# A change to a kernel

A Trainium2 kernel in raw Bass. Each change is traced through the code before it is run; then its result is given, and at the end why.

## The inputs

The reference program's inputs, by name, type and shape:

~~~text
x: float32 [8, 128, 512]
itok_B_0_7: int32 [8]
condB_scale: float32 [8]
itok_Bx4096x4096_0_255: int32 [8, 512, 512]
condB_wscale: float32 [8]
itok_Bx4096_0_255: int32 [8, 512]
condB_bscale: float32 [8]
_lenS: int32 [8]
L0_cond_W: float32 [512, 512]
L0_cond_Wr: float32 [8, 512]
L0_cond_A: float32 [8, 16, 512]
L0_cond_B: float32 [8, 512, 16]
L1_cond_weight: float32 [512, 512]
L1_cond_bias: float32 [512]
~~~

## The kernel

This version passes the check below.

~~~python
import concourse.bass as bass
from concourse import mybir
from contextlib import ExitStack
P = 128
BATCH = 8
SEQ = 128
D = 512
E = 8
R = 16
NW = 8
TOP_K = 2
LANG_BIAS = 5.0
SCALING = 2.0
KC = D // P
TOK = BATCH * SEQ
HALVES = 2
TH = TOK // HALVES
TILES = TOK // P
TPH = TILES // HALVES
ER = E * R
AG = ER + E
XW = 2 * D + AG
PAIRS = KC // 2
PD = 2 * D
QUADS = NW // 2
WQ_PIECES = PAIRS * QUADS
WQ_SLOTS = 6
SF = 3 * NW + KC
WARM = 7
XW = 2 * D + AG
def cond_resid_kernel(nc, xw_t, x1_t, be_t, w1_t, wq_t, small_t, out_t):
    fp32 = mybir.dt.float32
    f32r = mybir.dt.float32r
    bf16 = mybir.dt.bfloat16
    i32 = mybir.dt.int32
    u32 = mybir.dt.uint32
    ALU = mybir.AluOpType
    ACT = mybir.ActivationFunctionType
    AX = mybir.AxisListType
    ctx = ExitStack()
    with ctx:
        def sb(name, shape, dt=fp32):
            return ctx.enter_context(nc.sbuf_tensor(name, shape, dt))
        def sem(name):
            return ctx.enter_context(nc.semaphore(name))
        xw = sb("xw", [P, KC, XW])
        w0 = xw[:, :, 0:D]
        x0 = xw[:, :, D:2 * D]
        ag = xw[:, :, 2 * D:XW]
        x1 = sb("x1", [P, KC, TH])
        be = sb("be", [P, D])
        act_hi = sb("act_hi", [P, 3, KC, TH], f32r)
        act_lo = sb("act_lo", [P, 3, KC, TH], f32r)
        Y_SLOT = [2, 0]
        w0_hi = sb("w0_hi", [P, KC, D], f32r)
        w0_lo = sb("w0_lo", [P, KC, D], f32r)
        be_hi = sb("be_hi", [P, D], f32r)
        be_lo = sb("be_lo", [P, D], f32r)
        w1 = sb("w1", [P, PAIRS, PD])
        w1_hi = sb("w1_hi", [P, PAIRS, PD], f32r)
        w1_lo = sb("w1_lo", [P, PAIRS, PD], f32r)
        wq = sb("wq", [P, WQ_SLOTS, 2, PD], i32)
        hx = sb("hx", [P, TILES, AG])
        hg = sb("hg", [P, TILES, ER])
        hgT_hi = sb("hgT_hi", [P, HALVES, TH], f32r)
        hgT_lo = sb("hgT_lo", [P, HALVES, TH], f32r)
        small = sb("small", [P, SF + 2 * NW + KC * NW])
        sf = small[:, 0:SF]
        scale, wscale, bscale = (sf[:, i * NW:(i + 1) * NW] for i in range(3))
        bias_o = sf[:, 3 * NW:3 * NW + KC]
        si = small[:, SF:].bitcast(i32)
        expert = si[:, 0:NW]
        sif = sb("sif", [P, 2 * NW + KC * NW])
        wcoef = sb("wcoef", [P, NW])
        bcoef = sb("bcoef", [P, NW])
        slen = sb("slen", [P, NW])
        shift = slen[:, 0:1]
        bprod = sb("bprod", [P, KC, NW])
        bsum = sb("bsum", [P, KC])
        b1 = sb("b1", [P, KC])
        lane = sb("lane", [P, TOP_K, E])
        lbias = sb("lbias", [P, TILES, E])
        lg = sb("lg", [P, TILES, E])
        top = sb("top", [P, TILES, 8])
        topi = sb("topi", [P, TILES, 8], u32)
        gap = sb("gap", [P, TILES])
        wts = sb("wts", [P, TILES, TOP_K])
        hot = sb("hot", [P, TILES, TOP_K, E])
        gates = sb("gates", [P, TILES, E])
        ident = sb("ident", [P, P])
        zeros = sb("zeros", [P, TH], bf16)
        tab = sb("tab", [P, 1])
        bank = [ctx.enter_context(nc.psum_tensor(f"bank{i}", [P, TH], fp32)) for i in range(8)]
        L0_BANK = [[0, 1, 2, 3], [4, 5, 6, 0]]
        H_BANK = [4 + n % 4 for n in range(TILES)]
        T_BANK = 7
        L1_BANK = [[1, 2, 3, 7], [4, 5, 6]]
        LAST_BANK = [0, 1]
        LAST_PIECE = HALVES * KC - 1
        OUT_PIECES = [(n // KC, n % KC, slice(0, TH)) for n in range(LAST_PIECE)]
        OUT_PIECES += [(HALVES - 1, KC - 1, slice(c, c + TH // 2)) for c in (0, TH // 2)]
        w0k0_in = sem("w0k0_in")
        x0k0_in = sem("x0k0_in")
        xw_in = [sem(f"xw_in{k}") for k in range(KC)]
        be_in = sem("be_in")
        x1_in = [sem(f"x1_in{j}") for j in range(2)]
        w1_in = [sem(f"w1_in{q}") for q in range(PAIRS)]
        wq_in = [sem(f"wq_in{j}") for j in range(WQ_PIECES)]
        small_in = sem("small_in")
        out_stored = sem("out_stored")
        x_hi = sem("x_hi")
        sif_s = sem("sif_s")
        w0_hi_s = sem("w0_hi_s")
        be_hi_s = sem("be_hi_s")
        w1_shifted = sem("w1_shifted")
        w1_hi_s = sem("w1_hi_s")
        hx_out = sem("hx_out")
        wts_s = sem("wts_s")
        hgT_hi_s = sem("hgT_hi_s")
        y_hi = sem("y_hi")
        out_s = sem("out_s")
        zeros_s = sem("zeros_s")
        w0_first_hi = sem("w0_first_hi")
        w0_lo_s = sem("w0_lo_s")
        x_lo = sem("x_lo")
        be_lo_s = sem("be_lo_s")
        gap_s = sem("gap_s")
        hg_s = sem("hg_s")
        hgT_lo_s = sem("hgT_lo_s")
        y_lo = sem("y_lo")
        dw = [sem(f"dw{k}") for k in range(KC)]
        w1_lo1_s = sem("w1_lo1_s")
        dve_step = sem("dve_step")
        lane_s = sem("lane_s")
        ident0 = sem("ident0")
        ident_s = sem("ident_s")
        w0_diag = sem("w0_diag")
        wcoef_s = sem("wcoef_s")
        shift_s = sem("shift_s")
        b1_s = sem("b1_s")
        ident1_s = sem("ident1_s")
        pool_step = sem("pool_step")
        w1_lo0_s = sem("w1_lo0_s")
        tile_mm = sem("tile_mm")
        l0_mm = sem("l0_mm")
        hgT_mm = sem("hgT_mm")
        l1_mm = sem("l1_mm")
        def x_of(h, k):
            return x0[:, k, :] if h == 0 else x1[:, k, :]
        block = ctx.enter_context(nc.Block())
        @block.sync
        def _(sp):
            def load_wq(j):
                if j >= WQ_SLOTS:
                    for k in range(2):
                        sp.wait_ge(dw[k], 2 * (j - WQ_SLOTS + 1))
                q, d = j // QUADS, 2 * (j % QUADS)
                sp.dma_start(wq[:, j % WQ_SLOTS, :, :], wq_t[:, q, d:d + 2, :]).then_inc(wq_in[j], 16)
            sp.dma_start(xw[:, 0, D:XW], xw_t[:, 0, D:XW]).then_inc(x0k0_in, 16)
            sp.dma_start(xw[:, 0, 0:D], xw_t[:, 0, 0:D]).then_inc(w0k0_in, 16)
            for k in range(1, KC):
                sp.dma_start(xw[:, k, :], xw_t[:, k, :]).then_inc(xw_in[k], 16)
            sp.dma_start(small[:, :], small_t).then_inc(small_in, 16)
            for j in range(2):
                sp.dma_start(x1[:, 2 * j:2 * j + 2, :], x1_t[:, 2 * j:2 * j + 2, :]).then_inc(x1_in[j], 16)
            for q in range(PAIRS):
                sp.dma_start(w1[:, q, :], w1_t[:, q, :]).then_inc(w1_in[q], 16)
                for j in range(q * QUADS, (q + 1) * QUADS):
                    load_wq(j)
                    if j == 1:
                        sp.dma_start(be[:, :], be_t).then_inc(be_in, 16)
            for n, (h, o, c) in enumerate(OUT_PIECES):
                sp.wait_ge(out_s, n + 1)
                sp.dma_start(out_t[:, h, o, c], xw[:, o, h * D + c.start:h * D + c.stop]).then_inc(out_stored, 16)
            sp.wait_ge(out_stored, 16 * len(OUT_PIECES))
        @block.gpsimd
        def _(pool):
            steps = [0]
            def link(ins):
                steps[0] += 1
                ins.then_inc(pool_step, 1)
                pool.wait_ge(pool_step, steps[0])
            def constants():
                pool.wait_ge(small_in, 16)
                nc.gpsimd.tensor_tensor(wcoef[:, :], scale, wscale, ALU.mult).then_inc(wcoef_s, 1)
                nc.gpsimd.tensor_tensor(bcoef[:, :], scale, bscale, ALU.mult)
                pool.wait_ge(sif_s, 1)
                link(nc.gpsimd.tensor_tensor(slen[:, :], scale, sif[:, NW:2 * NW], ALU.mult))
                n = NW // 2
                while n:
                    ins = nc.gpsimd.tensor_tensor(slen[:, 0:n], slen[:, 0:n], slen[:, n:2 * n], ALU.add)
                    link(ins) if n > 1 else ins.then_inc(shift_s, 1)
                    n //= 2
                link(nc.gpsimd.tensor_tensor(bprod[:, :, :], bcoef[:, :].unsqueeze(1).to_broadcast([P, KC, NW]),
                                             sif[:, 2 * NW:].rearrange("p (k i) -> p k i", k=KC), ALU.mult))
                n = NW // 2
                while n:
                    link(nc.gpsimd.tensor_tensor(bprod[:, :, 0:n], bprod[:, :, 0:n], bprod[:, :, n:2 * n], ALU.add))
                    n //= 2
                link(nc.gpsimd.tensor_tensor(bsum[:, :], bprod[:, :, 0:1].rearrange("p k i -> p (k i)"), bias_o, ALU.add))
                nc.gpsimd.tensor_tensor(b1[:, :], bsum[:, :], shift.to_broadcast([P, KC]), ALU.add).then_inc(b1_s, 1)
            nc.gpsimd.memset(ident[:, :], 0.0).then_inc(ident0, 1)
            nc.gpsimd.iota(lane[:, :, :], pattern=[[0, TOP_K], [1, E]], base=0, channel_multiplier=0,
                           allow_small_or_imprecise_dtypes=True).then_inc(lane_s, 1)
            pool.wait_ge(ident0, 1)
            nc.gpsimd.affine_select(out=ident[:, :], in_=ident[:, :], compare_op=ALU.not_equal, fill=1.0,
                                    base=0, pattern=[[-1, P]], channel_multiplier=1).then_inc(ident_s, 1)
            pool.wait_ge(ident_s, 1)
            for k in range(1, KC):
                pool.wait_ge(xw_in[k], 16)
                dg = w0[:, k, k * P:(k + 1) * P]
                nc.gpsimd.tensor_tensor(dg, dg, ident[:, :], ALU.add).then_inc(w0_diag, 1)
            pool.wait_ge(lane_s, 1)
            constants()
            for k in range(2):
                c = slice(k * D, (k + 1) * D)
                pool.wait_ge(w1_hi_s, k + 1)
                nc.gpsimd.tensor_tensor(w1_lo[:, 0, c], w1[:, 0, c], w1_hi[:, 0, c].bitcast(fp32),
                                        ALU.subtract).then_inc(w1_lo0_s, 1)
            pool.wait_ge(dw[2], 3)
            pool.wait_ge(dw[3], 1)
            for k in range(2, KC):
                c = (k % 2) * D + k * P
                nc.gpsimd.tensor_tensor(w1[:, 1, c:c + P], w1[:, 1, c:c + P], ident[:, :],
                                        ALU.add).then_inc(ident1_s, 1)
        @block.scalar
        def _(act):
            act.wait_ge(zeros_s, 1)
            nc.scalar.activation(tab[:, :], zeros[:, 0:1], ACT.Sigmoid)
            def split_x(h, k):
                nc.scalar.copy(act_hi[:, h, k, :], x_of(h, k)).then_inc(x_hi, 1)
            def add_shift(q):
                act.wait_ge(w1_in[q], 16)
                nc.scalar.activation(w1[:, q, :], w1[:, q, :], ACT.Identity,
                                     bias=shift).then_inc(w1_shifted, 1)
            def evacuate(n):
                act.wait_ge(tile_mm, n + 1)
                nc.scalar.copy(hx[:, n, :], bank[H_BANK[n]][:, 0:AG]).then_inc(hx_out, 1)
            def split_hgT(h):
                act.wait_ge(hgT_mm, h + 1)
                nc.scalar.copy(hgT_hi[:, h, :], bank[T_BANK][:, :]).then_inc(hgT_hi_s, 1)
            def split_y(n):
                h, m = n // KC, n % KC
                act.wait_ge(l0_mm, n + 1)
                nc.scalar.copy(act_hi[:, Y_SLOT[h], m, :], bank[L0_BANK[h][m]][:, :]).then_inc(y_hi, 1)
            def split_w1(k):
                act.wait_ge(dw[k], NW)
                nc.scalar.copy(w1_hi[:, k // 2, (k % 2) * D:(k % 2 + 1) * D],
                               w1[:, k // 2, (k % 2) * D:(k % 2 + 1) * D]).then_inc(w1_hi_s, 1)
            act.wait_ge(x0k0_in, 16)
            split_x(0, 0)
            for k in range(1, KC):
                act.wait_ge(xw_in[k], 16)
                split_x(0, k)
                act.wait_ge(w0_diag, k)
                nc.scalar.copy(w0_hi[:, k, :], w0[:, k, :]).then_inc(w0_hi_s, 1)
            act.wait_ge(small_in, 16)
            nc.scalar.copy(sif[:, :], si[:, :]).then_inc(sif_s, 1)
            for k in range(KC):
                act.wait_ge(x1_in[k // 2], 16)
                split_x(1, k)
            act.wait_ge(shift_s, 1)
            add_shift(0)
            for n in range(TILES):
                evacuate(n)
            act.wait_ge(gap_s, 1)
            for j, sign in ((0, -1.0), (1, 1.0)):
                nc.scalar.activation(wts[:, :, j], gap[:, :], ACT.Sigmoid, scale=sign).then_inc(wts_s, 1)
            act.wait_ge(be_in, 16)
            nc.scalar.copy(be_hi[:, :], be[:, :]).then_inc(be_hi_s, 1)
            add_shift(1)
            split_hgT(0)
            split_y(0)
            split_w1(0)
            split_y(1)
            split_w1(1)
            split_y(2)
            split_y(3)
            split_hgT(1)
            for n in range(KC, 2 * KC):
                split_y(n)
            split_w1(2)
            split_w1(3)
            act.wait_ge(b1_s, 1)
            for n, (h, o, c) in enumerate(OUT_PIECES):
                act.wait_ge(l1_mm, n + 1)
                b = L1_BANK[h][o] if n < LAST_PIECE else LAST_BANK[n - LAST_PIECE]
                nc.scalar.activation(xw[:, o, h * D + c.start:h * D + c.stop], bank[b][:, 0:c.stop - c.start], ACT.Identity,
                                     bias=b1[:, o:o + 1]).then_inc(out_s, 1)
        @block.vector
        def _(dve):
            steps = [0]
            def link(ins):
                steps[0] += 1
                ins.then_inc(dve_step, 1)
                dve.wait_ge(dve_step, steps[0])
            def x_low(h, k):
                dve.wait_ge(x_hi, KC * h + k + 1)
                nc.vector.tensor_tensor(act_lo[:, h, k, :], x_of(h, k), act_hi[:, h, k, :].bitcast(fp32),
                                        ALU.subtract).then_inc(x_lo, 1)
            def w0_low(k):
                nc.vector.tensor_tensor(w0_lo[:, k, :], w0[:, k, :], w0_hi[:, k, :].bitcast(fp32),
                                        ALU.subtract).then_inc(w0_lo_s, 1)
            def w0_rows(k):
                x_low(0, k)
                dve.wait_ge(w0_hi_s, k)
                w0_low(k)
            def language_bias():
                dve.wait_ge(small_in, 16)
                dve.wait_ge(lane_s, 1)
                link(nc.vector.tensor_tensor(lbias[:, :, :], lane[:, 0, :].unsqueeze(1).to_broadcast([P, TILES, E]),
                                             expert.unsqueeze(2).to_broadcast([P, TILES, E]), ALU.is_equal))
                link(nc.vector.tensor_scalar(lbias[:, :, :], lbias[:, :, :], LANG_BIAS, None, ALU.mult))
            def add_identity0():
                dve.wait_ge(w1_shifted, 1)
                for j in range(2):
                    c = j * D + j * P
                    last = nc.vector.tensor_tensor(w1[:, 0, c:c + P], w1[:, 0, c:c + P], ident[:, :], ALU.add)
                link(last)
            def add_delta(k, i):
                q, j = k // 2, (k // 2) * QUADS + i // 2
                c = slice((k % 2) * D, (k % 2 + 1) * D)
                dve.wait_ge(wq_in[j], 16)
                if i:
                    dve.wait_ge(dw[k], i)
                nc.vector.scalar_tensor_tensor(w1[:, q, c], wq[:, j % WQ_SLOTS, i % 2, c], wcoef[:, i:i + 1],
                                               w1[:, q, c], ALU.mult, ALU.add).then_inc(dw[k], 1)
            def add_pair(q, i):
                add_delta(2 * q, i)
                add_delta(2 * q + 1, i)
            def route():
                dve.wait_ge(hx_out, TILES)
                link(nc.vector.tensor_tensor(lg[:, :, :], hx[:, :, ER:AG], lbias[:, :, :], ALU.add))
                for n in range(TILES):
                    last = nc.vector.max(top[:, n, :], lg[:, n, :])
                link(last)
                nc.vector.tensor_tensor(gap[:, :], top[:, :, 1], top[:, :, 0], ALU.subtract).then_inc(gap_s, 1)
                for n in range(TILES):
                    last = nc.vector.max_index(topi[:, n, :], top[:, n, :], lg[:, n, :])
                link(last)
                link(nc.vector.tensor_tensor(
                    hot[:, :, :, :], lane[:, :, :].unsqueeze(1).to_broadcast([P, TILES, TOP_K, E]),
                    topi[:, :, 0:TOP_K].unsqueeze(3).to_broadcast([P, TILES, TOP_K, E]), ALU.is_equal))
                dve.wait_ge(wts_s, TOP_K)
                link(nc.vector.scalar_tensor_tensor(
                    hot[:, :, :, :].rearrange("p t j e -> p (t j) e"),
                    hot[:, :, :, :].rearrange("p t j e -> p (t j) e"), SCALING,
                    wts[:, :, :].rearrange("p t j -> p (t j)").unsqueeze(2).to_broadcast([P, TILES * TOP_K, E]),
                    ALU.mult, ALU.mult))
                link(nc.vector.tensor_tensor(gates[:, :, :], hot[:, :, 0, :], hot[:, :, 1, :], ALU.add))
                for h in range(HALVES):
                    gate(h)
            def gate(h):
                ts = slice(h * TPH, (h + 1) * TPH)
                h4 = hg[:, ts, :].rearrange("p t (e r) -> p t e r", e=E)
                hx4 = hx[:, ts, 0:ER].rearrange("p t (e r) -> p t e r", e=E)
                nc.vector.tensor_tensor(h4, hx4, gates[:, ts, :].unsqueeze(3).to_broadcast([P, TPH, E, R]),
                                        ALU.mult).then_inc(hg_s, 1)
            def hgT_low(h):
                dve.wait_ge(hgT_hi_s, h + 1)
                nc.vector.tensor_tensor(hgT_lo[:, h, :], bank[T_BANK][:, :], hgT_hi[:, h, :].bitcast(fp32),
                                        ALU.subtract).then_inc(hgT_lo_s, 1)
            def y_low(n):
                h, m = n // KC, n % KC
                dve.wait_ge(y_hi, n + 1)
                nc.vector.tensor_tensor(act_lo[:, Y_SLOT[h], m, :], bank[L0_BANK[h][m]][:, :],
                                        act_hi[:, Y_SLOT[h], m, :].bitcast(fp32), ALU.subtract).then_inc(y_lo, 1)
            def w1_low(k):
                q, c = k // 2, slice((k % 2) * D, (k % 2 + 1) * D)
                dve.wait_ge(w1_hi_s, k + 1)
                nc.vector.tensor_tensor(w1_lo[:, q, c], w1[:, q, c], w1_hi[:, q, c].bitcast(fp32),
                                        ALU.subtract).then_inc(w1_lo1_s, 1)
            nc.vector.memset(zeros[:, :], 0.0).then_inc(zeros_s, 1)
            x_low(0, 0)
            dve.wait_ge(w0k0_in, 16)
            nc.vector.tensor_copy(w0_hi[:, 0, P:D], w0[:, 0, P:D]).then_inc(w0_first_hi, 1)
            dve.wait_ge(ident_s, 1)
            link(nc.vector.tensor_tensor(w0[:, 0, 0:P], w0[:, 0, 0:P], ident[:, :], ALU.add))
            nc.vector.tensor_copy(w0_hi[:, 0, 0:P], w0[:, 0, 0:P]).then_inc(w0_first_hi, 1)
            dve.wait_ge(w0_first_hi, 2)
            w0_low(0)
            w0_rows(1)
            w0_rows(2)
            w0_rows(3)
            language_bias()
            for k in range(KC):
                x_low(1, k)
            add_identity0()
            dve.wait_ge(wcoef_s, 1)
            for i in range(3):
                add_pair(0, i)
            route()
            for i in range(3, 5):
                add_pair(0, i)
            dve.wait_ge(be_hi_s, 1)
            nc.vector.tensor_tensor(be_lo[:, :], be[:, :], be_hi[:, :].bitcast(fp32), ALU.subtract).then_inc(be_lo_s, 1)
            hgT_low(0)
            for i in range(5, NW):
                add_pair(0, i)
            for n in range(KC):
                y_low(n)
            hgT_low(1)
            dve.wait_ge(w1_shifted, PAIRS)
            add_delta(2, 0)
            add_delta(2, 1)
            add_delta(3, 0)
            add_delta(2, 2)
            for n in range(KC, 2 * KC):
                y_low(n)
            dve.wait_ge(ident1_s, 2)
            for i in range(1, NW - 2):
                add_delta(3, i)
                add_delta(2, i + 2)
            add_delta(3, NW - 2)
            w1_low(2)
            add_delta(3, NW - 1)
            w1_low(3)
        @block.tensor
        def _(pe):
            def mm3(dst, w_hi, w_lo, a_hi, a_lo, first, last):
                nc.tensor.matmul(dst, w_hi, a_hi, start=first, stop=False)
                nc.tensor.matmul(dst, w_hi, a_lo, start=False, stop=False)
                return nc.tensor.matmul(dst, w_lo, a_hi, start=False, stop=last)
            def l0_step(h, m, k):
                mm3(bank[L0_BANK[h][m]][:, :], w0_hi[:, k, m * P:(m + 1) * P], w0_lo[:, k, m * P:(m + 1) * P],
                    act_hi[:, h, k, :], act_lo[:, h, k, :], k == 0, False)
            def l0_rows(k):
                pe.wait_ge(x_hi, k + 1)
                if k:
                    pe.wait_ge(w0_hi_s, k)
                for m in range(1, KC + 1):
                    if k == 0:
                        pe.wait_ge(w0_first_hi, 1 + m // KC)
                    l0_product(w0_hi, act_hi, m % KC, k)
                pe.wait_ge(x_lo, k + 1)
                for m in range(KC):
                    l0_product(w0_hi, act_lo, m, k)
                pe.wait_ge(w0_lo_s, k + 1)
                for m in range(KC):
                    l0_product(w0_lo, act_hi, m, k)
            def l0_product(w, a, m, k):
                nc.tensor.matmul(bank[L0_BANK[0][m]][:, :], w[:, k, m * P:(m + 1) * P], a[:, 0, k, :],
                                 start=k == 0 and w is w0_hi and a is act_hi, stop=False)
            def lora_step(h, m):
                mm3(bank[L0_BANK[h][m]][:, :], be_hi[:, m * P:(m + 1) * P], be_lo[:, m * P:(m + 1) * P],
                    hgT_hi[:, h, :], hgT_lo[:, h, :], False, True).then_inc(l0_mm, 1)
            def expert(n, k):
                h, c = n // TPH, (n % TPH) * P
                return nc.tensor.matmul(bank[H_BANK[n]][:, 0:AG], x_of(h, k)[:, c:c + P], ag[:, k, :],
                                        start=k == 0, stop=k == KC - 1)
            def expert_rows(k):
                pe.wait_ge(xw_in[k] if k else x0k0_in, 16)
                for n in range(TPH):
                    last = expert(n, k)
                    if k == KC - 1:
                        last.then_inc(tile_mm, 1)
            def experts(n):
                pe.wait_ge(hx_out, n - 3)
                for k in range(KC):
                    last = expert(n, k)
                last.then_inc(tile_mm, 1)
            def transpose_hg(h):
                pe.wait_ge(hg_s, h + 1)
                for j in range(TPH):
                    last = nc.tensor.transpose(bank[T_BANK][:, j * P:(j + 1) * P], hg[:, h * TPH + j, :], ident[:, :])
                last.then_inc(hgT_mm, 1)
            def l1_step(b, h, o, k, c=slice(0, TH)):
                s, w = Y_SLOT[h], (k % 2) * D + o * P
                return mm3(bank[b][:, 0:c.stop - c.start], w1_hi[:, k // 2, w:w + P], w1_lo[:, k // 2, w:w + P],
                           act_hi[:, s, k, c], act_lo[:, s, k, c], k == 0, k == KC - 1)
            pe.wait_ge(zeros_s, 1)
            for _ in range(WARM):
                nc.tensor.matmul(bank[T_BANK][:, :], zeros[:, 0:P], zeros[:, :], start=True, stop=True)
            for k in range(KC - 1):
                expert_rows(k)
                l0_rows(k)
            expert_rows(KC - 1)
            for j in range(2):
                pe.wait_ge(x1_in[j], 16)
            for n in range(TPH, TILES):
                experts(n)
            l0_rows(KC - 1)
            pe.wait_ge(hx_out, 5)
            pe.wait_ge(x_lo, 2 * KC)
            for k in range(KC):
                l0_step(1, 0, k)
            pe.wait_ge(hx_out, 6)
            for k in range(KC):
                l0_step(1, 1, k)
            pe.wait_ge(hx_out, TILES)
            pe.wait_ge(ident_s, 1)
            transpose_hg(0)
            for k in range(KC):
                l0_step(1, 2, k)
            pe.wait_ge(be_lo_s, 1)
            pe.wait_ge(hgT_lo_s, 1)
            for m in range(KC):
                lora_step(0, m)
            transpose_hg(1)
            pe.wait_ge(y_lo, 1)
            for k in range(KC):
                l0_step(1, KC - 1, k)
            pe.wait_ge(hgT_lo_s, 2)
            for m in range(KC):
                lora_step(1, m)
            pe.wait_ge(y_lo, KC)
            for k in range(2):
                pe.wait_ge(w1_lo0_s, k + 1)
                for o in range(KC):
                    l1_step(L1_BANK[0][o], 0, o, k)
            for o in range(KC - 1):
                pe.wait_ge(y_lo, KC + max(o + 1, 2))
                for k in range(2):
                    l1_step(L1_BANK[1][o], 1, o, k)
            pe.wait_ge(y_lo, 2 * KC)
            for k in range(2):
                l1_step(LAST_BANK[0], 1, KC - 1, k, OUT_PIECES[LAST_PIECE][2])
            pe.wait_ge(w1_lo1_s, 1)
            for o in range(KC):
                l1_step(L1_BANK[0][o], 0, o, 2)
            pe.wait_ge(w1_lo1_s, 2)
            for o in range(KC):
                l1_step(L1_BANK[0][o], 0, o, 3).then_inc(l1_mm, 1)
            for o in range(KC - 1):
                l1_step(L1_BANK[1][o], 1, o, 2)
                l1_step(L1_BANK[1][o], 1, o, 3).then_inc(l1_mm, 1)
            pe.wait_ge(out_s, 1)
            for n in range(2):
                for k in range(2 if n == 0 else 0, KC):
                    last = l1_step(LAST_BANK[n], 1, KC - 1, k, OUT_PIECES[LAST_PIECE + n][2])
                last.then_inc(l1_mm, 1)
def kernel(x, itok_B_0_7, condB_scale, itok_Bx4096x4096_0_255, condB_wscale, itok_Bx4096_0_255, condB_bscale,
           _lenS, L0_cond_W, L0_cond_Wr, L0_cond_A, L0_cond_B, L1_cond_weight, L1_cond_bias):
    import numpy as np
    import concourse.bacc as bacc
    from concourse import mybir as mb
    from concourse.bass_utils import run_bass_kernel_spmd
    def rows_on_partitions(m):
        return np.asarray(m).reshape(KC, P, -1).transpose(1, 0, 2)
    def every_partition(v):
        return np.ascontiguousarray(np.broadcast_to(np.asarray(v), (P, NW)))
    x = np.asarray(x).reshape(HALVES, TH, KC, P).transpose(3, 0, 2, 1)
    ag = np.concatenate([np.asarray(L0_cond_A).reshape(ER, D), np.asarray(L0_cond_Wr)], axis=0)
    be = np.asarray(L0_cond_B).transpose(0, 2, 1).reshape(ER, D)
    wq = np.asarray(itok_Bx4096x4096_0_255)
    arrays = {
        "xw_t": np.concatenate([rows_on_partitions(np.asarray(L0_cond_W).T), x[:, 0], rows_on_partitions(ag.T)], axis=2),
        "x1_t": x[:, 1],
        "be_t": be,
        "w1_t": rows_on_partitions(np.asarray(L1_cond_weight).T).reshape(P, PAIRS, PD),
        "wq_t": wq.transpose(2, 0, 1).reshape(PAIRS, 2, P, NW, D).transpose(2, 0, 3, 1, 4).reshape(P, PAIRS, NW, PD),
        "small_t": np.concatenate([
            every_partition(condB_scale), every_partition(condB_wscale), every_partition(condB_bscale),
            np.asarray(L1_cond_bias).reshape(KC, P).T, every_partition(itok_B_0_7).view(np.float32),
            every_partition(_lenS).view(np.float32),
            np.ascontiguousarray(np.asarray(itok_Bx4096_0_255).reshape(NW, KC, P).transpose(2, 1, 0).reshape(P, -1)
                                 ).view(np.float32)], axis=1),
    }
    nc = bacc.Bacc("TRN2", target_bir_lowering=False, num_devices=1)
    args = []
    for name in arrays:
        arrays[name] = np.ascontiguousarray(arrays[name])
        a = arrays[name]
        args.append(nc.dram_tensor(name, a.shape, mb.dt.from_np(a.dtype), kind="ExternalInput").ap())
    out = nc.dram_tensor("out_t", (P, HALVES, KC, TH), mb.dt.float32, kind="ExternalOutput").ap()
    cond_resid_kernel(nc, *args, out)
    r = run_bass_kernel_spmd(nc, [arrays], core_ids=[0])
    out_t = r.results[0]["out_t"]
    return out_t.transpose(1, 3, 2, 0).reshape(BATCH, SEQ, D)
~~~

## The check

Each version is built for the chip and then run in the instruction-level simulator with its race detector on. The run must end, and the outputs must be finite and agree with the reference within bounds. A version can fail by a data race, a semaphore race, a deadlock, NaN or inf, wrong values, a read of memory that it has not written, or a refusal by the build. The simulator fills memory that was never written with NaN and refuses most reads of bytes that still belong to an earlier tile.

## Change 1, to the kernel above

~~~diff
--- before.py
+++ after.py
@@ -28,7 +28,7 @@
 SF = 3 * NW + KC
 WARM = 7
 XW = 2 * D + AG
-def cond_resid_kernel(nc, xw_t, x1_t, be_t, w1_t, wq_t, small_t, out_t):
+def cond_resid_kernel(nc, x0k0_t, w0k0_t, xw_t, x1_t, be_t, w1_t, wq_t, small_t, out_t):
     fp32 = mybir.dt.float32
     f32r = mybir.dt.float32r
     bf16 = mybir.dt.bfloat16
@@ -88,7 +88,7 @@
         hot = sb("hot", [P, TILES, TOP_K, E])
         gates = sb("gates", [P, TILES, E])
         ident = sb("ident", [P, P])
-        zeros = sb("zeros", [P, TH], bf16)
+        ones = nc.const_aps.tensor(1.0, [P, TH], bf16)
         tab = sb("tab", [P, 1])
         bank = [ctx.enter_context(nc.psum_tensor(f"bank{i}", [P, TH], fp32)) for i in range(8)]
         L0_BANK = [[0, 1, 2, 3], [4, 5, 6, 0]]
@@ -105,6 +105,7 @@
         be_in = sem("be_in")
         x1_in = [sem(f"x1_in{j}") for j in range(2)]
         w1_in = [sem(f"w1_in{q}") for q in range(PAIRS)]
+        wq_first_in = [sem(f"wq_first_in{i}") for i in range(2)]
         wq_in = [sem(f"wq_in{j}") for j in range(WQ_PIECES)]
         small_in = sem("small_in")
         out_stored = sem("out_stored")
@@ -119,7 +120,6 @@
         hgT_hi_s = sem("hgT_hi_s")
         y_hi = sem("y_hi")
         out_s = sem("out_s")
-        zeros_s = sem("zeros_s")
         w0_first_hi = sem("w0_first_hi")
         w0_lo_s = sem("w0_lo_s")
         x_lo = sem("x_lo")
@@ -130,6 +130,7 @@
         y_lo = sem("y_lo")
         dw = [sem(f"dw{k}") for k in range(KC)]
         w1_lo1_s = sem("w1_lo1_s")
+        out_half_s = sem("out_half_s")
         dve_step = sem("dve_step")
         lane_s = sem("lane_s")
         ident0 = sem("ident0")
@@ -154,24 +155,29 @@
                 if j >= WQ_SLOTS:
                     for k in range(2):
                         sp.wait_ge(dw[k], 2 * (j - WQ_SLOTS + 1))
-                q, d = j // QUADS, 2 * (j % QUADS)
-                sp.dma_start(wq[:, j % WQ_SLOTS, :, :], wq_t[:, q, d:d + 2, :]).then_inc(wq_in[j], 16)
-            sp.dma_start(xw[:, 0, D:XW], xw_t[:, 0, D:XW]).then_inc(x0k0_in, 16)
-            sp.dma_start(xw[:, 0, 0:D], xw_t[:, 0, 0:D]).then_inc(w0k0_in, 16)
+                if j == 0:
+                    for i in range(2):
+                        sp.dma_start(wq[:, 0, i, :], wq_t[0, :, i, :]).then_inc(wq_first_in[i], 16)
+                    return
+                sp.dma_start(wq[:, j % WQ_SLOTS, :, :], wq_t[j]).then_inc(wq_in[j], 16)
+            sp.dma_start(xw[:, 0, D:XW], x0k0_t).then_inc(x0k0_in, 16)
+            sp.dma_start(xw[:, 0, 0:D], w0k0_t).then_inc(w0k0_in, 16)
             for k in range(1, KC):
-                sp.dma_start(xw[:, k, :], xw_t[:, k, :]).then_inc(xw_in[k], 16)
+                sp.dma_start(xw[:, k, :], xw_t[k - 1]).then_inc(xw_in[k], 16)
             sp.dma_start(small[:, :], small_t).then_inc(small_in, 16)
             for j in range(2):
-                sp.dma_start(x1[:, 2 * j:2 * j + 2, :], x1_t[:, 2 * j:2 * j + 2, :]).then_inc(x1_in[j], 16)
+                sp.dma_start(x1[:, 2 * j:2 * j + 2, :], x1_t[j]).then_inc(x1_in[j], 16)
             for q in range(PAIRS):
-                sp.dma_start(w1[:, q, :], w1_t[:, q, :]).then_inc(w1_in[q], 16)
+                sp.dma_start(w1[:, q, :], w1_t[q]).then_inc(w1_in[q], 16)
                 for j in range(q * QUADS, (q + 1) * QUADS):
                     load_wq(j)
                     if j == 1:
                         sp.dma_start(be[:, :], be_t).then_inc(be_in, 16)
             for n, (h, o, c) in enumerate(OUT_PIECES):
                 sp.wait_ge(out_s, n + 1)
-                sp.dma_start(out_t[:, h, o, c], xw[:, o, h * D + c.start:h * D + c.stop]).then_inc(out_stored, 16)
+                if n > LAST_PIECE:
+                    sp.wait_ge(out_half_s, 1)
+                sp.dma_start(out_t[h, o, :, c], xw[:, o, h * D + c.start:h * D + c.stop]).then_inc(out_stored, 16)
             sp.wait_ge(out_stored, 16 * len(OUT_PIECES))
         @block.gpsimd
         def _(pool):
@@ -225,8 +231,7 @@
                                         ALU.add).then_inc(ident1_s, 1)
         @block.scalar
         def _(act):
-            act.wait_ge(zeros_s, 1)
-            nc.scalar.activation(tab[:, :], zeros[:, 0:1], ACT.Sigmoid)
+            nc.scalar.activation(tab[:, :], ones[:, 0:1], ACT.Sigmoid)
             def split_x(h, k):
                 nc.scalar.copy(act_hi[:, h, k, :], x_of(h, k)).then_inc(x_hi, 1)
             def add_shift(q):
@@ -285,6 +290,7 @@
             for n, (h, o, c) in enumerate(OUT_PIECES):
                 act.wait_ge(l1_mm, n + 1)
                 b = L1_BANK[h][o] if n < LAST_PIECE else LAST_BANK[n - LAST_PIECE]
+                c = slice(c.start, c.stop - P) if n > LAST_PIECE else c
                 nc.scalar.activation(xw[:, o, h * D + c.start:h * D + c.stop], bank[b][:, 0:c.stop - c.start], ACT.Identity,
                                      bias=b1[:, o:o + 1]).then_inc(out_s, 1)
         @block.vector
@@ -320,7 +326,7 @@
             def add_delta(k, i):
                 q, j = k // 2, (k // 2) * QUADS + i // 2
                 c = slice((k % 2) * D, (k % 2 + 1) * D)
-                dve.wait_ge(wq_in[j], 16)
+                dve.wait_ge(wq_in[j] if j else wq_first_in[i], 16)
                 if i:
                     dve.wait_ge(dw[k], i)
                 nc.vector.scalar_tensor_tensor(w1[:, q, c], wq[:, j % WQ_SLOTS, i % 2, c], wcoef[:, i:i + 1],
@@ -370,10 +376,9 @@
                 dve.wait_ge(w1_hi_s, k + 1)
                 nc.vector.tensor_tensor(w1_lo[:, q, c], w1[:, q, c], w1_hi[:, q, c].bitcast(fp32),
                                         ALU.subtract).then_inc(w1_lo1_s, 1)
-            nc.vector.memset(zeros[:, :], 0.0).then_inc(zeros_s, 1)
-            x_low(0, 0)
             dve.wait_ge(w0k0_in, 16)
             nc.vector.tensor_copy(w0_hi[:, 0, P:D], w0[:, 0, P:D]).then_inc(w0_first_hi, 1)
+            x_low(0, 0)
             dve.wait_ge(ident_s, 1)
             link(nc.vector.tensor_tensor(w0[:, 0, 0:P], w0[:, 0, 0:P], ident[:, :], ALU.add))
             nc.vector.tensor_copy(w0_hi[:, 0, 0:P], w0[:, 0, 0:P]).then_inc(w0_first_hi, 1)
@@ -415,6 +420,11 @@
             w1_low(2)
             add_delta(3, NW - 1)
             w1_low(3)
+            h, o, c = OUT_PIECES[-1]
+            dve.wait_ge(b1_s, 1)
+            dve.wait_ge(l1_mm, len(OUT_PIECES))
+            nc.vector.tensor_scalar(xw[:, o, h * D + c.stop - P:h * D + c.stop], bank[LAST_BANK[1]][:, P:2 * P],
+                                    b1[:, o:o + 1], None, ALU.add).then_inc(out_half_s, 1)
         @block.tensor
         def _(pe):
             def mm3(dst, w_hi, w_lo, a_hi, a_lo, first, last):
@@ -468,9 +478,8 @@
                 s, w = Y_SLOT[h], (k % 2) * D + o * P
                 return mm3(bank[b][:, 0:c.stop - c.start], w1_hi[:, k // 2, w:w + P], w1_lo[:, k // 2, w:w + P],
                            act_hi[:, s, k, c], act_lo[:, s, k, c], k == 0, k == KC - 1)
-            pe.wait_ge(zeros_s, 1)
             for _ in range(WARM):
-                nc.tensor.matmul(bank[T_BANK][:, :], zeros[:, 0:P], zeros[:, :], start=True, stop=True)
+                nc.tensor.matmul(bank[T_BANK][:, :], ones[:, 0:P], ones, start=True, stop=True)
             for k in range(KC - 1):
                 expert_rows(k)
                 l0_rows(k)
@@ -543,12 +552,16 @@
     ag = np.concatenate([np.asarray(L0_cond_A).reshape(ER, D), np.asarray(L0_cond_Wr)], axis=0)
     be = np.asarray(L0_cond_B).transpose(0, 2, 1).reshape(ER, D)
     wq = np.asarray(itok_Bx4096x4096_0_255)
+    xw = np.concatenate([rows_on_partitions(np.asarray(L0_cond_W).T), x[:, 0], rows_on_partitions(ag.T)], axis=2)
     arrays = {
-        "xw_t": np.concatenate([rows_on_partitions(np.asarray(L0_cond_W).T), x[:, 0], rows_on_partitions(ag.T)], axis=2),
-        "x1_t": x[:, 1],
+        "x0k0_t": xw[:, 0, D:],
+        "w0k0_t": xw[:, 0, 0:D],
+        "xw_t": xw[:, 1:].transpose(1, 0, 2),
+        "x1_t": x[:, 1].reshape(P, 2, 2, TH).transpose(1, 0, 2, 3),
         "be_t": be,
-        "w1_t": rows_on_partitions(np.asarray(L1_cond_weight).T).reshape(P, PAIRS, PD),
-        "wq_t": wq.transpose(2, 0, 1).reshape(PAIRS, 2, P, NW, D).transpose(2, 0, 3, 1, 4).reshape(P, PAIRS, NW, PD),
+        "w1_t": rows_on_partitions(np.asarray(L1_cond_weight).T).reshape(P, PAIRS, PD).transpose(1, 0, 2),
+        "wq_t": wq.transpose(2, 0, 1).reshape(PAIRS, 2, P, NW, D).transpose(0, 3, 2, 1, 4).reshape(
+            PAIRS, QUADS, 2, P, PD).transpose(0, 1, 3, 2, 4).reshape(WQ_PIECES, P, 2, PD),
         "small_t": np.concatenate([
             every_partition(condB_scale), every_partition(condB_wscale), every_partition(condB_bscale),
             np.asarray(L1_cond_bias).reshape(KC, P).T, every_partition(itok_B_0_7).view(np.float32),
@@ -562,8 +575,8 @@
         arrays[name] = np.ascontiguousarray(arrays[name])
         a = arrays[name]
         args.append(nc.dram_tensor(name, a.shape, mb.dt.from_np(a.dtype), kind="ExternalInput").ap())
-    out = nc.dram_tensor("out_t", (P, HALVES, KC, TH), mb.dt.float32, kind="ExternalOutput").ap()
+    out = nc.dram_tensor("out_t", (HALVES, KC, P, TH), mb.dt.float32, kind="ExternalOutput").ap()
     cond_resid_kernel(nc, *args, out)
     r = run_bass_kernel_spmd(nc, [arrays], core_ids=[0])
     out_t = r.results[0]["out_t"]
-    return out_t.transpose(1, 3, 2, 0).reshape(BATCH, SEQ, D)
+    return out_t.transpose(0, 3, 1, 2).reshape(BATCH, SEQ, D)
~~~

### Trace

1. The diff, hunk by hunk.
- Signature: `x0k0_t`, `w0k0_t` added.
- `zeros` (SBUF) becomes `ones = nc.const_aps.tensor(1.0, [P, TH], bf16)`.
- Semaphores: `wq_first_in[0..1]` and `out_half_s` added, `zeros_s` removed.
- SP: loads take blocks of re-laid DRAM tensors; piece 0 of `wq` goes as two DMAs; the last store also waits on `out_half_s`; `out_t[h, o, :, c]`.
- ACT: the warm-up Sigmoid reads `ones`; the last output piece shrinks by P columns.
- DVE: memset removed, `x_low(0, 0)` moved down, the `add_delta` wait altered, a final `tensor_scalar` added that reads `bank[LAST_BANK[1]]`.
- PE: `zeros_s` wait removed, warm-up matmuls read `ones`.
- Host: arrays and output permuted.

2. Do the arguments match? The dict order is x0k0, w0k0, xw, x1, be, w1, wq, small, the same as the parameters after `nc`. AG = 128 + 8 = 136 and XW = 1160. `xw[:, 0, D:]` is [128, 648], equal to `xw[:, 0, D:XW]` on chip. `w0k0_t` is [128, 512]. `xw_t` is (3, 128, 1160), and k = 1, 2, 3 read indices 0, 1, 2. All shapes agree.

3. x1: the host array `x` is (P, HALVES, KC, TH). `x[:, 1].reshape(P, 2, 2, TH).transpose(1, 0, 2, 3)` gives (2, P, 2, TH), so `x1_t[j]` holds k = 2j and 2j+1. This matches the slice 2j:2j+2. `w1_t` is (2, P, 1024), and index q gives the former `[:, q, :]`.

4. wq: after the first reshape the dims are (q, kk, p, i, d). `transpose(0, 3, 2, 1, 4)` makes (q, i, p, kk, d). The reshape splits i into (i//2, i%2) and merges kk, d into 1024. `transpose(0, 1, 3, 2, 4)` makes (q, quad, p, i%2, 1024), flattened to index q*4 + quad = j. The old source for j = 5 was q = 1, d = 2:4, and the new index 5 is q = 1, quad = 1, i = 2, 3. These are identical bytes.

5. Is every `wq` piece waited for? For j = 0, `sp.dma_start(wq[:, 0, i, :], wq_t[0, :, i, :])` increments `wq_first_in[i]`. DVE has j = 0 only for k in {0, 1} with i in {0, 1}, so the index is valid and each reads slot 0, row i. i = 2 has j = 1 and waits `wq_in[1]`. A middle trip, k = 2 and i = 2, has j = 5 and waits `wq_in[5]`. The last, k = 3 and i = 7, has j = 7. Nobody waits on `wq_in[0]`, which is never incremented. Reuse of slot 0 by j = 6 still waits `dw[0]`, `dw[1]` ≥ 2, after both rows are read. The early `return` leaves only `load_wq`, so `be` is still loaded after j = 1.

6. Output layout: (HALVES, KC, P, TH), stored at `[h, o, :, c]`. The host `transpose(0, 3, 1, 2)` gives (h, t, kc, p), which reshapes to tokens by D. Correct.

7. `ones`: are the bytes written before PE and ACT read them? The removed `zeros_s` waits guarded only `zeros`. The code that initialises the constant is not printed, so nothing is concluded against it. The value is finite. The seven warm-up matmuls leave 128.0 in bank 7, and tile 3 (`H_BANK[3]` = 7) begins with `start=k == 0` on the same PE queue. The Trainium skill's PSUM page says that `first_mm` clears the bits and overwrites, so no residue reaches a result. Two bf16 operands suit a matmul.

8. Moving `x_low(0, 0)`: could this deadlock? DVE first needs `w0k0_in`, incremented by an SP DMA with no prior wait, then `x_hi` ≥ 1 from ACT, which needs only `x0k0_in`. PE's row 0 needs `x_hi` 1, `w0_first_hi` 1 and 2, then `x_lo` 1. DVE produces all of its share without waiting on PE. The `ident_s` wait depends on Pool alone. No cycle.

9. The tail. OUT_PIECES has 7 full pieces plus (1, 3, 0:256) and (1, 3, 256:512), nine in all. ACT at n = 8 takes c = 256:384 and reads `bank[1][:, 0:128]`. DVE reads `bank[1][:, 128:256]` and writes columns 384:512. The destinations are disjoint. The DVE operand is fp32 from PSUM, with one [P, 1] scalar `b1`, waited by `b1_s`. Legal.

10. Are old users of the destination `xw[:, 3, 896:1024]` finished? PE's expert reads of x0 precede `l1_mm` 9 in order, DVE's own `x_low(0, 3)` is covered by DVE's later waits on `dve_step`, and ACT's split is seen by `x_hi`. The store of n = 8 waits `out_s` 9 and `out_half_s` 1, so both parts are ready. Closed.

11. What orders the two tail reads of bank 1? ACT: `act.wait_ge(l1_mm, n + 1)` with n = 8, so 9. DVE: `dve.wait_ge(l1_mm, len(OUT_PIECES))`, also 9. DVE does not wait on `out_s`, and ACT does not wait on `out_half_s`. Both reads cover all 128 partitions of the same 2 KiB bank. The PSUM page says two engines on one bank × quadrant collide even when both only read and even at disjoint columns; ScalarE-read with VectorE-read raised the error on every execute. Disjoint columns do not help.

12. Could other work separate them? ACT may still be on n = 7, reading bank 0, when `l1_mm` reaches 9, but that is timing only. Both engines are otherwise free and are released by the same increment. Elsewhere the pairs are ordered: `y_low(n)` waits `y_hi` n+1 after ACT's read, `hgT_low` waits `hgT_hi_s`, and bank 7 is rewritten only after `hgT_lo_s` 1. The tail pair is the only same-bank pair of ACT and DVE without an order.

13. PE against this tail: the last matmul group precedes `l1_mm` 9, and bank 1 was freed by `pe.wait_ge(out_s, 1)`. No write races it.

14. Weighing: layouts, splits and waits all close. One place stays open, the unordered ACT and DVE reads of bank 1. Both are reads, so a detector that looks only for a write would let them by; one that applies the bank rule would report a conflict. The forecast is a PSUM bank conflict at the last output piece, with a pass as the real alternative.

Verdict before the run: it fails with a data race (chance of passing: 42 in 100).

### Result

The version failed with a data race.

~~~text
PsumBankConflict: PSUM bank conflict (core 0): Activation READ(bank1) and the earlier DVE READ(bank1) both use PSUM bank 1, partitions 0-31, and nothing orders them: the earlier instruction is DVE instruction #88 and engine Activation is only synchronized with DVE instructions through #87.
Prior Instruction I-438 : DVE TensorScalarPtr wait:S[l1_mm]>=9 out=[dt.float32@xw_set+4376:[[4640, 128], [1, 128]]] in=[dt.float32@bank1_set+128:[[512, 128], [1, 128]], dt.float32@b1_set+3:[[4, 128], [1, 1]]] op0=AluOpType.add reverse0=False op1=AluOpType.bypass reverse1=False apply_transpose=False is_tensor_scalar_addr=False is_scalar_tensor_tensor=False is_tensor_tensor_scan=False negate_second_output=False  update:S[out_half_s]++1
Current Instruction I-241 : ACT Activation wait:S[l1_mm]>=9 out=[dt.float32@xw_set+4248:[[4640, 128], [1, 128]]] in=[dt.float32@bank1_set:[[512, 128], [1, 128]], dt.float32@b1_set+3:[[4, 128], [1, 1]], 1, 0] func=ActivationFunctionType.Identity  update:S[out_s]++1
  F
~~~

## Trying a fix

Step 11 of the trace found this fault: I-241 on ACT and I-438 on DVE both read bank1 after `l1_mm` >= 9, unordered. The new DVE tail lacks an order against ACT's last read. A wait on `out_s` supplies it without regrouping the matmuls over another bank.

~~~diff
--- before.py
+++ after.py
@@ -424,4 +424,5 @@
             dve.wait_ge(b1_s, 1)
             dve.wait_ge(l1_mm, len(OUT_PIECES))
+            dve.wait_ge(out_s, len(OUT_PIECES))
             nc.vector.tensor_scalar(xw[:, o, h * D + c.stop - P:h * D + c.stop], bank[LAST_BANK[1]][:, P:2 * P],
                                     b1[:, o:o + 1], None, ALU.add).then_inc(out_half_s, 1)
~~~

ACT increments `out_s` once for each of nine pieces, so the count 9 includes its read of bank 1, and DVE reads only afterwards. ACT never waits on `out_half_s`, so no cycle forms; SP still waits on both counts before the last store. The split of the piece remains, but its two reads no longer overlap. The remaining risk is a fault hidden behind this one, such as one in the constant operand; the layouts and other waits close. Chance of passing: 93 in 100.

The patched version passed the check.

The pass confirms that this wait satisfies the checker; the patched version was not run on a chip. The patch cures the fault: ACT's read ends before DVE's begins. It gives up the overlap of the two halves that the split could offer. Another place to mend is PE's last group, with DVE's P columns in a different bank that ACT has already read, such as bank 2 after `out_s` 2.

## Why change 1 failed

The Trainium skill's PSUM page gives the rule: two engines may not access one bank and quadrant together, reads against reads and disjoint columns included. Before the change ACT alone read both last pieces. A run on a chip would go wrong as well if the reads overlap: that page reports error 1004 and mostly wrong data for colliding readers.

The trace in hindsight. The forecast was right, at 42 in 100 for a pass. Step 11 decided it, by setting both waits at `l1_mm` 9 and applying the bank rule to two reads; step 12 rightly kept ACT's possible delay on n = 7 from counting as an order.

The doubt in step 14, whether the checker reports a conflict between two reads, is settled: it does. Step 7 left open the initialisation of the constant behind `ones`, which is not printed; the patched version keeps `ones`, so the simulator accepts it. The re-laid arrays, the split `wq` piece and the moved `x_low(0, 0)` also stand in the patched version, which fits steps 2 to 6 and 8. The trace named no second fault, and the run showed none.

To carry over. When ScalarE and VectorE both read one PSUM bank in the same 32-partition quadrant, look for waits, direct or through another engine, that order the two reads: disjoint columns and a shared matmul wait do not keep them apart.
